# A change to a kernel

A Trainium2 kernel in raw Bass. Each change is traced through the code before it is run; then its result is given, and at the end why.

## The inputs

From the reference program:

~~~python
kernel_name = 'mk_gnn_preln_d2_gnn_r8_1e467a'
~~~

The reference program's inputs, by name, type and shape:

~~~text
x: float32 [6250, 256]
src: int32 [206250]
dst: int32 [206250]
edge_attr_2: float32 [206250, 2]
edge_attr_64: float32 [206250, 64]
L0_gnn_W_w: float32 [256, 256]
L0_gnn_We_w: float32 [64, 256]
L0_gnn_a_src: float32 [8, 32]
L0_gnn_a_dst: float32 [8, 32]
L0_gnn_a_edge: float32 [8, 32]
L1_gnn_W_forward: float32 [64, 256]
L1_gnn_W_reverse: float32 [64, 256]
L1_gnn_attn_forward: float32 [1, 4, 64]
~~~

## The kernel

This version passes the check below. Parts that the changes do not touch are left out, as marked.

~~~python
from contextlib import ExitStack
import concourse.bass as bass
from concourse import mybir
F32 = mybir.dt.float32
I32 = mybir.dt.int32
BF16 = mybir.dt.bfloat16
ALU = mybir.AluOpType
ACT = mybir.ActivationFunctionType
AX_X = mybir.AxisListType.X
P = 128
N = 6250
E = 206250
D = 256
EF = 64
EPS = 1e-5
H0, F0 = 8, 32
H1, F1 = 4, 64
RING = 4
J = 14
SB = P * J
KSB = -(-E // SB)
KSB += -KSB % RING
FRONT = KSB * SB - E
assert 0 < FRONT < SB
W = D + 8
W1 = 2 * F1 + 2 * H1
WIN = 64
MAX_WINDOWS = KSB + N // WIN + 1
NROWS = 6400
TILES = N // P
LAST0 = N - P
BIG = 1.0e30
NO_NODE = -1.0
def ge(eng, sem, value):
    if not isinstance(value, int) or value > 0:
        eng.wait_ge(sem, value)
def bc(ap, shape, *axes):
    for a in axes:
        ap = ap.unsqueeze(a)
    return ap.to_broadcast(shape)
class Chain:
    def __init__(self, eng, sem):
        self.eng, self.sem, self.base, self.n = eng, sem, 0, 0
    def start(self, base):
        self.base, self.n = base, 0
    def done(self, ins):
        self.n += 1
        ins.then_inc(self.sem, 1)
        return self.n
    def after(self, n=None):
        ge(self.eng, self.sem, self.base + (self.n if n is None else n))
def bank(nc, ctx, name, shape):
    size = 1
    for n in shape[1:]:
        size *= n
    whole = ctx.enter_context(nc.psum_tensor(name, [P, -(-size // 512) * 512], F32))
    view = whole[0:shape[0], 0:size]
    if len(shape) == 2:
        return view
    axes = "abcd"[:len(shape) - 1]
    return view.rearrange(f"p ({' '.join(axes)}) -> p {' '.join(axes)}", **dict(zip(axes, shape[1:])))
def make_identity(nc, pool, ident, sem):
    nc.gpsimd.memset(ident[:], 0.0).then_inc(sem, 1)
    pool.wait_ge(sem, 1)
    nc.gpsimd.affine_select(out=ident[:], in_=ident[:], compare_op=ALU.not_equal, fill=1.0, base=0,
                            pattern=[[-1, P]], channel_multiplier=1).then_inc(sem, 1)
def edge_tables(nc, src, dst, dst_f, src_pad, acc, adst, keep):
    with ExitStack() as ctx:
        def sb(name, shape, dt=F32):
            return ctx.enter_context(nc.sbuf_tensor(name, shape, dt))
        def sem(name):
            return ctx.enter_context(nc.semaphore(name))
        R = 125
# ... lines 74 to 86 left out
        ends_ps = ctx.enter_context(nc.psum_tensor("et_ends_ps", [P, 2 * KSB], F32))
# ... lines 88 to 98 left out
        def _(sp):
            sp.dma_start(edges[:], dst.rearrange("(p e) -> p e", p=R)).then_inc(s_dst, 16)
            sp.wait_ge(s_set, 1)
            with nc.allow_non_contiguous_dma(reason="one element per superblock"):
                body = dst[SB - FRONT:E]
                sp.dma_start(ends_i[:, 1:KSB], body.rearrange("(k e) -> k e", e=SB)[:, 0:1]
                             .rearrange("k e -> e k")).then_inc(s_ends, 16)
                sp.dma_start(ends_i[:, KSB + 1:2 * KSB], body.rearrange("(k e) -> k e", e=SB)[:, SB - 1:SB]
                             .rearrange("k e -> e k")).then_inc(s_ends, 16)
            sp.dma_start(ends_i[:, KSB:KSB + 1], dst[SB - FRONT - 1:SB - FRONT].unsqueeze(0)).then_inc(s_ends, 16)
            sp.dma_start(src_pad[FRONT:FRONT + E].rearrange("(p e) -> p e", p=R),
                         src.rearrange("(p e) -> p e", p=R)).then_inc(s_out, 16)
            sp.wait_ge(s_pads, 4)
            sp.dma_start(src_pad[0:FRONT].unsqueeze(0), pad_i[:]).then_inc(s_out, 16)
            sp.dma_start(dst_f[0:FRONT + 1].unsqueeze(0), pad_f[:]).then_inc(s_out, 16)
            sp.dma_start(dst_f[FRONT + 1 + E:FRONT + 1 + E + J + 1].unsqueeze(0), pad_f[:, 0:J + 1]).then_inc(s_out, 16)
            n_out = 4
            for a in acc:
                sp.dma_start(a.rearrange("(p r) c -> p r c", p=P),
                             bc(zero[:], [P, NROWS // P, W], 1)).then_inc(s_out, 16)
                n_out += 1
            sp.dma_start(adst[N:NROWS, :].rearrange("(p r) c -> p (r c)", p=50), zero_bf[0:50, :]).then_inc(s_out, 16)
            sp.wait_ge(s_float, 1)
            sp.dma_start(dst_f[FRONT + 1:FRONT + 1 + E].rearrange("(p e) -> p e", p=R), edges_f[:]).then_inc(s_out, 16)
            n_out += 2
            sp.wait_ge(s_out, 16 * n_out)
        @block.gpsimd
        def _(pool):
            nc.gpsimd.iota(rowid[:], pattern=[[0, 1]], base=0, channel_multiplier=1,
                           allow_small_or_imprecise_dtypes=True).then_inc(s_rowid, 1)
        @block.vector
        def _(dve):
            step = Chain(dve, s_dve)
            nc.vector.memset(ends_i[:], 0).then_inc(s_set, 1)
            nc.vector.memset(pad_f[:], NO_NODE).then_inc(s_pads, 1)
            nc.vector.memset(pad_i[:], 0).then_inc(s_pads, 1)
            nc.vector.memset(zero[:], 0.0).then_inc(s_pads, 1)
            nc.vector.memset(zero_bf[:], 0.0).then_inc(s_pads, 1)
            step.done(nc.vector.memset(ones[:], 1.0))
            step.done(nc.vector.memset(ones_row[:], 1.0))
            step.done(nc.vector.memset(keep["win_i"][:], 0))
            dve.wait_ge(s_dst, 16)
            nc.vector.tensor_copy(edges_f[:], edges[:]).then_inc(s_float, 1)
            dve.wait_ge(s_ends, 48)
            step.done(nc.vector.tensor_copy(keep["base_i"][:], ends_i[:, 0:KSB]))
            step.done(nc.vector.tensor_copy(ends_f[:], ends_i[:]))
            step.after()
            step.done(nc.vector.tensor_tensor(span_i[:, 0:KSB], ends_i[:, KSB:2 * KSB], ends_i[:, 0:KSB], ALU.subtract))
            step.after()
            step.done(nc.vector.tensor_single_scalar(span_i[:, KSB:2 * KSB], span_i[:, 0:KSB], WIN.bit_length() - 1, op=ALU.arith_shift_right))
            step.after()
            step.done(nc.vector.tensor_copy(span_f[:, 0:KSB], span_i[:, KSB:2 * KSB]))
            step.after()
            step.done(nc.vector.tensor_scalar(span_f[:, KSB:2 * KSB], span_f[:, 0:KSB], 1.0, None, ALU.add))
            step.after()
            step.done(nc.vector.tensor_tensor_scan(span_f[:, 0:KSB], ones[:], span_f[:, KSB:2 * KSB], 0.0,
                                                   ALU.mult, ALU.add))
            step.after()
            step.done(nc.vector.tensor_copy(keep["win_i"][:, 1:KSB + 1], span_f[:, 0:KSB]))
            dve.wait_ge(s_bc, 1)
            dve.wait_ge(s_rowid, 1)
            step.done(nc.vector.tensor_copy(keep["base_f"][:], ends_ps[:, 0:KSB]))
            step.after()
            step.done(nc.vector.tensor_tensor(keep["last_rel"][:], ends_ps[:, KSB:2 * KSB], keep["base_f"][:], ALU.subtract))
            step.done(nc.vector.tensor_scalar(keep["minus_node"][:], keep["base_f"][:], rowid[:, 0:1], -1.0,
                                              ALU.add, ALU.mult))
            step.after()
        @block.tensor
        def _(pe):
            pe.wait_ge(s_dve, 5)
            nc.tensor.matmul(ends_ps[:], ones_row[:], ends_f[:], start=True, stop=True).then_inc(s_bc, 1)
# ... lines 170 to 172 left out
    def step(u, s):
        for lag, fn in stages:
            t = u - lag
            if not isinstance(u, int):
                fn(t, (s - lag) % RING, t * P)
            elif 0 <= t <= TILES:
                fn(t, t % RING, t * P if t < TILES else LAST0)
# ... lines 180 to 187 left out
def use_of(t, s):
    return t // RING + 1 if isinstance(t, int) else (t - s) // RING + 1
def node_stage(nc, layer, x, acc0, x1, table, adst, weights, keep):
# ... lines 191 to 194 left out
    CH = TILES // 4
    with ExitStack() as ctx:
        def sb(name, shape, dt=F32):
            return ctx.enter_context(nc.sbuf_tensor(tag + name, shape, dt))
        def sem(name):
            return ctx.enter_context(nc.semaphore(tag + name))
        def ps(name, shape):
            return bank(nc, ctx, tag + name, shape)
# ... lines 203 to 262 left out
        STORES = 1 if second else 2
        def tiles_of(a, n):
            return a[n * CH * P:(n + 1) * CH * P, :].rearrange("(t p) c -> p t c", p=P)
        @block.sync
        def _(sp):
            for n in range(4):
                sp.dma_start(xs[:, n * CH:(n + 1) * CH, :], tiles_of(x, n)).then_inc(s_x[n], 16)
            sp.dma_start(xs[:, TILES, :], x[LAST0:N, :]).then_inc(s_x[4], 16)
            if not second:
                sp.dma_start(w_in[:], weights["W"].rearrange("(c p) n -> p c n", p=P)).then_inc(s_w, 16)
                for n, a in enumerate(("a_src", "a_dst", "a_edge")):
                    sp.dma_start(a_row[:, n, :], bc(weights[a].rearrange("h f -> (h f)"), [P, D], 0)).then_inc(s_w, 16)
                for half in range(2):
                    sp.dma_start(we[EF * half:EF * half + EF, :], weights["We"]).then_inc(s_w, 16)
            else:
                sp.dma_start(w_in[:, 0, :], weights["Wf"]).then_inc(s_w, 16)
                sp.dma_start(w_in[:, 1, :], weights["Wr"]).then_inc(s_w, 16)
                with nc.allow_non_contiguous_dma(reason="256 weights, turned"):
                    sp.dma_start(a_row[:], weights["attn"][0].rearrange("h f -> f h")).then_inc(s_w, 16)
                def load(t, s, r0):
                    ge(sp, s_low, t - RING + 1)
                    sp.dma_start(sums[s][:], acc0[bass.ds(r0, P), :]).then_inc(s_sums[s], 16)
                over_tiles(sp, [(0, load)])
                sp.wait_ge(s_new, TILES + 1)
                for n in range(4):
                    sp.dma_start(tiles_of(x1, n), xs[:, n * CH:(n + 1) * CH, :]).then_inc(s_x1, 16)
                sp.wait_ge(s_x1, 64)
                sp.dma_start(x1[LAST0:N, :], xs[:, TILES, :]).then_inc(s_x1, 16)
                sp.wait_ge(s_x1, 80)
        @block.gpsimd
        def _(pool):
            make_identity(nc, pool, ident, s_id)
        @block.vector
        def _(dve):
            V = nc.vector
            stat_c = Chain(dve, s_stat)
            def statistics(t, s):
                c, b, xt = stat_c, s % 2, xs[:, bass.ds(t, 1), :].rearrange("p o d -> p (o d)")
                c.start(3 * t)
                c.done(V.bn_stats(stats[b][:], xt))
                c.after()
                dve.sem_inc(s_gate, 1)
                c.done(V.bn_aggr(mv[b][:], stats[b][:]))
                c.after()
                c.done(V.tensor_copy(mean[:, bass.ds(t, 1)], mv[b][:, 0:1]))
                V.tensor_scalar(var_eps[:, bass.ds(t, 1)], mv[b][:, 1:2], EPS, None, ALU.add).then_inc(s_var, 1)
# ... lines 309 to 319 left out
                def divide(t, s, r0):
                    c = agg_c
                    c.start(3 * t)
                    dve.wait_ge(s_sums[s], 16 * use_of(t, s))
                    c.done(V.tensor_scalar(den[:, 0:H0], sums[s][:, D:D + H0], 1e-30, None, ALU.max))
                    c.after()
                    c.done(V.reciprocal(den[:, H0:2 * H0], den[:, 0:H0]))
                    c.after()
                    c.done(V.tensor_tensor(heads(agg[s][:]), heads(sums[s][:, 0:D]),
                                           bc(den[:, H0:2 * H0], [P, H0, F0], 2), ALU.mult))
                    c.after()
                    V.tensor_scalar(low[s][:], agg[s][:], 0.0, None, ALU.min).then_inc(s_low, 1)
                def update(t, s, r0):
                    c, xt = upd_c, xs[:, bass.ds(t, 1), :].rearrange("p o d -> p (o d)")
                    c.start(t)
                    c.done(V.scalar_tensor_tensor(part_new[:], agg[s][:], 0.0, xt, ALU.max, ALU.add))
                    dve.wait_ge(s_exp, t + 1)
                    c.after()
                    V.scalar_tensor_tensor(xt, low_exp[s][:], -1.0, part_new[:], ALU.add, ALU.add).then_inc(s_new, 1)
                    dve.wait_ge(s_new, t + 1)
                    dve.sem_inc(s_gate, 1)
                    statistics(t, s)
# ... lines 342 to 371 left out
            def normalize(t, s, r0):
                ge(dve, s_hTp, t - RING + 1)
                V.tensor_scalar(h[s][:], xs[:, bass.ds(t, 1), :].rearrange("p o d -> p (o d)"), mean[:, bass.ds(t, 1)],
                                rstd[:, bass.ds(t, 1)], ALU.subtract, ALU.mult).then_inc(s_h, 1)
# ... lines 376 to 393 left out
        def _(pe):
            pe.wait_ge(s_id, 2)
            if second:
                pe.wait_ge(s_w, 48)
                for c in range(2):
                    cs = slice(c * P, (c + 1) * P)
                    o = c * W1
                    for n in range(2):
                        nc.tensor.transpose(w_ps[:, o + n * F1:o + (n + 1) * F1], w_in[:, n, cs], ident[0:F1, 0:F1])
                        last = nc.tensor.matmul(w_ps[:, o + 2 * F1 + n * H1:o + 2 * F1 + (n + 1) * H1],
                                                w_in[:, n, cs], a_row[:], start=True, stop=True)
                    last.then_inc(s_wps, 1)
            pe.wait_ge(s_rhs, 3)
            def turn(t, s, r0):
                pe.wait_ge(s_h, t + 1)
                ge(pe, s_hT, t - 1)
                for c in range(2):
                    last = nc.tensor.transpose(hT_ps[s % 2][:, c, :], h[s][:, c * P:(c + 1) * P], ident[:])
                last.then_inc(s_hTp, 1)
            def product(t, s, r0):
                pe.wait_ge(s_hT, t + 1)
                ge(pe, s_row, t - 1)
                for c in range(2):
                    last = nc.tensor.matmul(row_ps[s % 2], hT[s][:, c, :], rhs[:, c, :], start=(c == 0), stop=(c == 1))
                last.then_inc(s_rowp, 1)
            over_tiles(pe, [(0, turn), (1, product)])
        @block.scalar
        def _(act):
            if second:
                def low_exps(t, s, r0):
                    act.wait_ge(s_low, t + 1)
                    ge(act, s_new, t - RING + 1)
                    nc.scalar.activation(low_exp[s][:], low[s][:], ACT.Exp).then_inc(s_exp, 1)
                over_tiles(act, [(0, low_exps)])
            act.wait_ge(s_var, TILES + 1)
            nc.scalar.activation(std[:], var_eps[:], ACT.Sqrt).then_inc(s_std, 1)
            def relu(t, s, r0):
                act.wait_ge(s_hTp, t + 1)
                ge(act, s_rowp, t - RING + 1)
                nc.scalar.activation(hT[s][:], hT_ps[s % 2], ACT.Relu).then_inc(s_hT, 1)
            def copy_row(t, s, r0):
                act.wait_ge(s_rowp, t + 1)
                ge(act, s_st[s], 16 * STORES * (use_of(t, s) - 1))
                nc.scalar.copy(row[s][:], row_ps[s % 2]).then_inc(s_row, 1)
            def store(t, s, r0):
                if isinstance(t, int) and t == TILES:
                    act.wait_ge(s_st[(TILES - 1) % RING], 16 * STORES * use_of(TILES - 1, (TILES - 1) % RING))
                act.wait_ge(s_row, t + 1)
                act.dma_start(table[bass.ds(r0, P), :], row[s][:, 0:width]).then_inc(s_st[s], 16)
                if not second:
                    act.wait_ge(s_parts, t + 1)
                    act.dma_start(adst[bass.ds(r0, P), :], parts[s][:]).then_inc(s_st[s], 16)
            over_tiles(act, [(0, relu), (1, copy_row), (3, store)])
            for s in range(RING):
                act.wait_ge(s_st[s], 16 * STORES * (-(-(TILES + 1 - s) // RING)))
def edge_stage(nc, layer, table, dst_f, src_pad, attr, adst, acc, keep, gmax, rings):
    first_layer = layer == 0
    H = H0 if first_layer else H1
    TW = W if first_layer else W1
    HJ = H * J
    AF = EF if first_layer else 2
    tag = f"e{layer}_"
    with ExitStack() as ctx:
        def sb(name, shape, dt=F32):
            return ctx.enter_context(nc.sbuf_tensor(tag + name, shape, dt))
        def sem(name):
            return ctx.enter_context(nc.semaphore(tag + name))
        def ps(name, shape):
            return bank(nc, ctx, tag + name, shape)
# ... lines 463 to 500 left out
        carry_ps = ps("carry_ps", [1, W])
        if first_layer:
            old = sb("old", [P, H])
            both = sb("both", [P, 2, H, J])
# ... lines 505 to 530 left out
        s_pool_setup = sem("pool_setup")
        s_idx, s_dwin, s_att, s_rows = rings
        s_go = sem("slot_granted")
        s_gate = sem("gate")
# ... lines 535 to 550 left out
        s_stored = sem("stored")
        if first_layer:
            s_dstbc = [sem(f"dst_bc_in{b}") for b in range(2)]
            s_adw = sem("adst_win_in")
# ... lines 555 to 568 left out
        SCAN = 11 if first_layer else 17
        MAX = 13 if first_layer else 6
        FRESH = 2 if first_layer else 3
        def over_superblocks(eng, stages):
            def cycle(u, s):
                for lead, fn in stages:
                    if not isinstance(u, int) or 0 <= u + lead < KSB:
                        fn(u + lead, (s + lead) % RING)
            for u in range(-max(lead for lead, _ in stages), RING):
                cycle(u, u % RING)
            with eng.Fori(1, KSB // RING - 1) as i:
                for s in range(RING):
                    cycle(RING * i + s, s)
            for u in range(KSB - RING, KSB):
                cycle(u, u % RING)
        def use(k, s, ring):
            before = 0 if first_layer else KSB // ring
            return before + (k // ring + 1 if isinstance(k, int) else (k - s) // ring + 1)
        def att_landed(k, s):
            return 16 * use(k, s, RING) + (16 * (layer + 1) if s == 0 else 0)
        def window_bounds(eng, k):
            lo = eng.value_load(keep["win_i"][0:1, bass.ds(k, 1)], min_val=0, max_val=MAX_WINDOWS)
            hi = eng.value_load(keep["win_i"][0:1, bass.ds(k + 1, 1)], min_val=1, max_val=MAX_WINDOWS)
            return lo, hi
        def window_row(eng, base, w, lo):
            return nc.s_assert_within(eng.snap(base + (w - lo) * WIN), 0, NROWS - WIN, skip_runtime_bounds_check_because=
                                      "a window begins at most WIN after its superblock's last destination")
        @block.sync
        def _(sp):
            def load(k, s):
                n = use(k, s, RING)
                e0 = SB * k
                ge(sp, s_rows[s], 16 * J * (n - 1))
                sp.dma_start(idx[s][:], src_pad[bass.ds(e0, SB)].rearrange("(p j) -> p j", p=P)).then_inc(s_idx[s], 16)
                ge(sp, s_scan, (k - RING + 1) * SCAN)
                sp.dma_start(dwin[s][:, 0:J], dst_f[bass.ds(e0, SB)].rearrange("(p j) -> p j", p=P))\
                  .then_inc(s_dwin[s], 16)
                sp.dma_start(dwin[s][:, J:J + 2], dst_f[bass.ds(e0 + J, SB)].rearrange("(p j) -> p j", p=P)[:, 0:2])\
                  .then_inc(s_dwin[s], 16)
                ge(sp, s_att_used, k - RING + 1)
                if isinstance(k, int) and k == 0:
                    p0, j0 = FRONT // J, FRONT % J
                    part = J - j0
                    sp.wait_ge(s_setup, 1)
                    sp.dma_start(att[s][p0:p0 + 1, j0:J, :], attr[0:part, :].unsqueeze(0)).then_inc(s_att[s], 16)
                    sp.dma_start(att[s][p0 + 1:P, :, :], attr[part:SB - FRONT, :].rearrange("(p j) c -> p j c", j=J))\
                      .then_inc(s_att[s], 16)
                else:
                    sp.dma_start(att[s][:], attr[bass.ds(e0 - FRONT, SB), :].rearrange("(p j) c -> p j c", j=J))\
                      .then_inc(s_att[s], 16)
            def load_dst_bc(k, s):
                ge(sp, s_dstbc_used, k - 1)
                b = s % 2
                sp.dma_start(dst_bc[b][:], bc(dst_f[bass.ds(SB * k + 1, SB)], [WIN, SB], 0)).then_inc(s_dstbc[b], 16)
            def first_adst(k, s):
                base = sp.value_load(keep["base_i"][0:1, bass.ds(k, 1)], min_val=0, max_val=N - 1)
                lo, _ = window_bounds(sp, k)
                if not isinstance(k, int) or k > 0:
                    sp.wait_ge(s_adw, (lo + k) * 16)
                sp.dma_start(adst_win[:], adst[bass.ds(base, WIN), :]).then_inc(s_adw, 16)
            def next_adst(k, s):
                base = sp.value_load(keep["base_i"][0:1, bass.ds(k, 1)], min_val=0, max_val=N - 1)
                lo, hi = window_bounds(sp, k)
                with sp.Fori(lo, hi) as w:
                    row = window_row(sp, base, w + 1, lo)
                    sp.wait_ge(s_adw, (w + (k + 1)) * 16)
                    sp.sem_inc(s_gate, 1)
                    sp.wait_ge(s_spread, w + 1)
                    sp.dma_start(adst_win[:], adst[bass.ds(row, WIN), :]).then_inc(s_adw, 16)
            over_superblocks(sp, [(RING, load)] + (
                [(RING, load_dst_bc), (RING - 1, next_adst), (RING, first_adst)] if first_layer else []))
            if first_layer:
                _, hi = window_bounds(sp, KSB - 1)
                sp.wait_ge(s_adw, (hi + KSB) * 16)
                sp.sem_inc(s_gate, 1)
        @block.gpsimd
        def _(pool):
            make_identity(nc, pool, ident, s_pool_setup)
            nc.gpsimd.iota(iota[:], pattern=[[1, WIN]], base=0, channel_multiplier=0,
                           allow_small_or_imprecise_dtypes=True).then_inc(s_pool_setup, 1)
            nc.gpsimd.iota(rowid[:], pattern=[[0, 1]], base=0, channel_multiplier=1,
                           allow_small_or_imprecise_dtypes=True).then_inc(s_pool_setup, 1)
            def gather(k, s):
                pool.wait_ge(s_idx[s], 16 * use(k, s, RING))
                ge(pool, s_msg, k - RING + 1)
                pool.sem_inc(s_go, 1)
                for j in range(J):
                    pool.indirect_dma_start(rows[s][:, j, :], None, table[:, :],
                                            bass.IndirectOffsetOnAxis(ap=idx[s][:, j:j + 1], axis=0))\
                        .then_inc(s_rows[s], 16)
            over_superblocks(pool, [(0, gather)])
            if not first_layer:
                pool.wait_ge(s_scan, KSB * SCAN)
                nc.gpsimd.partition_all_reduce(gmax[:], keep["gmax_part"][:], P, bass.bass_isa.ReduceOp.max)\
                    .then_inc(s_go, 1)
                pool.wait_ge(s_go, KSB + 1)
        @block.vector
        def _(dve):
            V = nc.vector
# ... lines 668 to 677 left out
            def scores_and_scans(k, s):
                n, b, c = use(k, s, RING), s % 2, scan
                c.start(k * SCAN)
                dw = dwin[s]
                dve.wait_ge(s_dwin[s], 32 * n)
                if not first_layer:
                    ge(dve, s_fresh, FRESH * (k - 1) + 1)
                c.done(V.tensor_scalar(drel[s][:], dw[:, 0:J + 1], keep["base_f"][:, bass.ds(k, 1)], None, ALU.subtract))
                c.done(V.tensor_copy(last_rel[s][:], keep["last_rel"][:, bass.ds(k, 1)]))
                c.done(V.tensor_scalar(headmask[:], dw[:, 1:J + 1], dw[:, 0:1], -BIG, ALU.not_equal, ALU.mult))
                c.done(V.tensor_scalar(tailmask[:], dw[:, 1:J + 1], dw[:, J + 1:J + 2], -BIG, ALU.not_equal, ALU.mult))
                c.done(V.tensor_tensor(cut[:], dw[:, 1:J + 2], dw[:, 0:J + 1], ALU.not_equal))
                c.after()
                c.done(V.tensor_scalar(link[:, 0:HJ].rearrange("p (h j) -> p h j", h=H)[:, :, 1:J],
                                       bc(cut[:, 1:J], [P, H, J - 1], 1), -BIG, None, ALU.mult))
                c.done(V.tensor_copy(edge_links[:, 0, :], headmask[:, J - 1:J].to_broadcast([P, H])))
                c.done(V.tensor_copy(edge_links[:, 1, :], tailmask[:, 0:1].to_broadcast([P, H])))
                ge(dve, s_z, 2 * k)
                dve.wait_ge(s_rows[s], 16 * J * n)
                if first_layer:
                    dve.wait_ge(s_edge_score, k + 1)
                    c.done(V.tensor_tensor(score[:], rows[s][:, :, D:D + H].rearrange("p j h -> p h j"),
                                           edge_score[b][:].rearrange("p j h -> p h j"), ALU.add))
                else:
                    dve.wait_ge(s_att[s], att_landed(k, s))
                    up = rows[s][:, :, 2 * F1:2 * F1 + 2 * H1].rearrange("p j (d h) -> p d h j", d=2)
                    c.done(V.tensor_tensor(t0[:], up[:, 0], bc(att[s][:, :, 0], hj, 1), ALU.mult))
                    c.done(V.tensor_tensor(t1[:], up[:, 1], bc(att[s][:, :, 1], hj, 1), ALU.mult))
                    c.after()
                    c.done(V.tensor_tensor(t2[:], t0[:], t1[:], ALU.add))
                    c.after()
                    c.done(V.scalar_tensor_tensor(score[:], t2[:], 0.2, t2[:], ALU.mult, ALU.max))
                c.after()
                if not first_layer:
                    if isinstance(k, int) and k == 0:
                        c.done(V.tensor_scalar(t0[:, 0, :], dw[:, 1:J + 1], NO_NODE, -BIG, ALU.is_equal, ALU.mult))
                        c.after()
                        c.done(V.tensor_tensor(t1[:], score[:], bc(t0[:, 0, :], hj, 1), ALU.add))
                        c.after()
                        c.done(V.tensor_reduce(keep["gmax_part"][:], t1[:], AX_X, ALU.max))
                    else:
                        c.done(V.tensor_reduce(kmax[:], score[:], AX_X, ALU.max))
                        c.after()
                        c.done(V.tensor_tensor(keep["gmax_part"][:], keep["gmax_part"][:], kmax[:], ALU.max))
                        c.done(V.memset(t0[:, 0, 0:1], 0.0))
                c.done(V.tensor_tensor_scan(flat(fwd), link[:, 0:HJ], flat(score), -BIG, ALU.add, ALU.max))
                c.done(V.tensor_tensor_scan(flat(bwd)[:, ::-1], link[:, 1:HJ + 1][:, ::-1], flat(score)[:, ::-1],
                                            -BIG, ALU.add, ALU.max))
                assert c.n == SCAN, (layer, c.n)
            def scans_across(k, s):
                c = high
                c.start(k * MAX)
                c.done(V.tensor_copy(fwd_T[:, 0:1], fwd_T[:, P:P + 1]))
                scan.start(k * SCAN)
                scan.after(SCAN)
                c.done(V.tensor_tensor(local[:], fwd[:], bwd[:], ALU.max))
                c.after(1)
                dve.wait_ge(s_links_T, k + 1)
                V.tensor_tensor_scan(fwd_T[:, 1:P + 1], links_T[:, 0, :], ends_ps[:, 0, :], fwd_T[:, 0:1],
                                     ALU.add, ALU.max).then_inc(s_T, 1)
                V.tensor_tensor_scan(bwd_T[:, 0:P][:, ::-1], links_T[:, 1, :][:, ::-1], ends_ps[:, 1, :][:, ::-1],
                                     -BIG, ALU.add, ALU.max).then_inc(s_T, 1)
            def maxima(k, s):
                b, c = s % 2, high
                c.start(k * MAX)
                c.n = 2
                if first_layer:
                    dve.wait_ge(s_node_score, k + 1)
                    part = lambda q: node_parts[b][:, :, q * H:(q + 1) * H].rearrange("p j h -> p h j")
                    c.done(V.tensor_tensor(node_two[:], part(0), part(1), ALU.add))
                dve.wait_ge(s_back, k + 1)
                c.done(V.tensor_tensor(from_prev[:], bc(headmask[:], hj, 1), bc(back_ps[:, 0, :], hj, 2), ALU.add))
                c.done(V.tensor_tensor(from_next[:], bc(tailmask[:], hj, 1), bc(back_ps[:, 1, :], hj, 2), ALU.add))
                if first_layer:
                    c.after(3)
                    c.done(V.tensor_tensor(node_score[:], node_two[:], part(2), ALU.add))
                    c.after(5)
                    c.done(V.tensor_tensor(across[:], from_prev[:], from_next[:], ALU.max))
                    c.after(6)
                    c.done(V.tensor_tensor(both[:, 0], score[:], node_score[:], ALU.add))
                    c.done(V.tensor_tensor(old[:], from_prev[:, :, 0], node_score[:, :, 0], ALU.add))
                    c.after(7)
                    c.done(V.tensor_tensor(top[:], across[:], local[:], ALU.max))
                    c.after(9)
                    c.done(V.scalar_tensor_tensor(old_l[:], old[:], 0.01, old[:], ALU.mult, ALU.max))
                    c.after(10)
                    c.done(V.tensor_tensor(both[:, 1], top[:], node_score[:], ALU.add))
                    c.after()
                    c.done(V.scalar_tensor_tensor(both_l[:], both[:], 0.01, both[:], ALU.mult, ALU.max))
                    c.after()
                    score_l, top_l, old_v = both_l[:, 0], both_l[:, 1], old_l[:]
                else:
                    c.after()
                    c.done(V.tensor_tensor(across[:], from_prev[:], from_next[:], ALU.max))
                    c.after()
                    c.done(V.tensor_tensor(top[:], across[:], local[:], ALU.max))
                    c.after()
                    score_l, top_l, old_v = score[:], top[:], from_prev[:, :, 0]
                assert c.n == MAX, (layer, c.n)
                ge(dve, s_exp, 2 * k)
                V.tensor_tensor(z[:], score_l, top_l, ALU.subtract).then_inc(s_z, 1)
                V.tensor_tensor(z_old[:], old_v, top_l[:, :, 0], ALU.subtract).then_inc(s_z, 1)
            def products(k, s):
                b = s % 2
                m = msg[b]
                dve.wait_ge(s_exp, 2 * k + 2)
                heads = m[:, :, 0:D].rearrange("p j (h f) -> p j h f", h=H)
                if first_layer:
                    V.tensor_tensor(heads, rows[s][:, :, 0:D].rearrange("p j (h f) -> p j h f", h=H),
                                    bc(m[:, :, D:D + H], [P, J, H, F0], 3), ALU.mult).then_inc(s_msg, 1)
                else:
                    prod = Chain(dve, s_prod)
                    prod.start(k)
                    dve.wait_ge(s_mix, 2 * J * k + 2 * J)
                    prod.done(V.tensor_tensor(mix[:], fwd_msg[b][:], rev_msg[b][:], ALU.add))
                    prod.after()
                    V.tensor_tensor(heads, bc(mix[:], [P, J, H, F1], 2), bc(m[:, :, D:D + H], [P, J, H, F1], 3),
                                    ALU.mult).then_inc(s_msg, 1)
            def carry_on(k, s):
                if isinstance(k, int) and k == 0:
                    V.memset(carry[:, 0:D], 0.0).then_inc(s_fresh, 1)
                    V.memset(carry[:, D:W], 0.0).then_inc(s_fresh, 1)
                    return
                V.tensor_tensor(carry[:, 0:D].rearrange("p (h f) -> p h f", h=H),
                                carry_ps[:, 0:D].rearrange("p (h f) -> p h f", h=H),
                                bc(fade[0:1, :], [1, H, D // H], 2), ALU.mult).then_inc(s_fresh, 1)
                V.tensor_tensor(carry[:, D:W].rearrange("p (g h) -> p g h", h=H),
                                carry_ps[:, D:W].rearrange("p (g h) -> p g h", h=H),
                                bc(fade[0:1, :], [1, 8 // H, H], 1), ALU.mult).then_inc(s_fresh, 1)
            def onehots(s, ready):
                b = s % 2
                V.tensor_tensor(onehot[b][:], bc(iota[:], [P, J, WIN], 1), bc(drel[s][:, 1:J + 1], [P, J, WIN], 2),
                                ALU.is_equal).then_inc(ready, 1)
                V.tensor_scalar(onehot_carry[b][:], iota[0:1, :], drel[s][0:1, 0:1], None, ALU.is_equal)\
                    .then_inc(ready, 1)
                V.tensor_tensor(pick_last[b][:], rowid[0:WIN, :], last_rel[s][0:WIN, :], ALU.is_equal).then_inc(ready, 1)
            def first_onehots(k, s):
                onehots(s, s_hot)
            def next_onehots(k, s):
                lo, hi = window_bounds(dve, k)
                with dve.Fori(lo, hi) as w:
                    dve.wait_ge(s_carry, w + 2)
                    V.tensor_scalar(drel[s][:], drel[s][:], -float(WIN), None, ALU.add).then_inc(s_next_hot, 1)
                    V.tensor_scalar(last_rel[s][:], last_rel[s][:], -float(WIN), None, ALU.add).then_inc(s_next_hot, 1)
                    dve.wait_ge(s_next_hot, 5 * w + 3)
                    onehots(s, s_next_hot)
                    dve.wait_ge(s_next_hot, 5 * w + 6)
            def segment_maximum(k, s):
                V.tensor_tensor(msg[s % 2][:, :, D + H:W].rearrange("p j h -> p h j"), top[:],
                                bc(cut[:, 1:J + 1], hj, 1), ALU.mult).then_inc(s_fresh, 1)
            dve.sem_inc(s_next_hot, 1)
            over_superblocks(dve, [(1, maxima)] + ([] if first_layer else [(1, segment_maximum)]) + [
                (2, scores_and_scans), (1, first_onehots), (1, products), (0, next_onehots), (1, carry_on),
                (2, scans_across)])
        @block.scalar
        def _(act):
            def node_onehots(i, b):
                act.wait_ge(s_act, i * 3 + 1)
                nc.scalar.activation(dist[:], dst_bc[b][:], ACT.Abs, bias=minus_node[:, 0:1]).then_inc(s_act, 1)
                act.wait_ge(s_act, i * 3 + 2)
                nc.scalar.activation(node_hot[:], dist[:], ACT.Relu, bias=1.0, scale=-1.0).then_inc(s_node_hot, 1)
                act.wait_ge(s_node_hot, i + 1)
                act.sem_inc(s_act, 1)
            def first_node_onehots(k, s):
                lo, _ = window_bounds(act, k)
                i, b = act.snap(lo + k), s % 2
                nc.scalar.copy(minus_node[:], keep["minus_node"][0:WIN, bass.ds(k, 1)]).then_inc(s_act, 1)
                act.wait_ge(s_dstbc[b], 16 * use(k, b, 2))
                node_onehots(i, b)
            def next_node_onehots(k, s):
                lo, hi = window_bounds(act, k)
                with act.Fori(lo, hi) as w:
                    i = act.snap(w + (k + 1))
                    act.wait_ge(s_spread, w + 1)
                    nc.scalar.activation(minus_node[:], minus_node[:], ACT.Copy, bias=-float(WIN)).then_inc(s_act, 1)
                    node_onehots(i, s % 2)
                act.sem_inc(s_dstbc_used, 1)
            def copy_att(k, s):
                act.wait_ge(s_attp, k + 1)
                ge(act, s_ae, k)
                nc.scalar.copy(att_T[:], att_ps).then_inc(s_attT, 1)
            def copy_node_parts(k, s):
                ge(act, s_z, 2 * k - 2)
                act.wait_ge(s_ad, k + 1)
                nc.scalar.copy(node_parts[s % 2][:], ad_ps).then_inc(s_node_score, 1)
            def copy_edge_score(k, s):
                act.wait_ge(s_ae, k + 1)
                nc.scalar.copy(edge_score[s % 2][:], ae_ps).then_inc(s_edge_score, 1)
            def exps(k, s):
                act.wait_ge(s_z, 2 * k + 2)
                ge(act, s_fresh, FRESH * k)
                nc.scalar.activation(msg[s % 2][:, :, D:D + H].rearrange("p j h -> p h j"), z[:], ACT.Exp)\
                    .then_inc(s_exp, 1)
                nc.scalar.activation(fade[:], z_old[:], ACT.Exp).then_inc(s_exp, 1)
            def links(k, s):
                act.wait_ge(s_ends, k + 1)
                nc.scalar.copy(links_T[:], ends_ps[:, 2:4, :]).then_inc(s_links_T, 1)
            def directed(k, s):
                b = s % 2
                act.wait_ge(s_rows[s], 16 * J * use(k, s, RING))
                ge(act, s_msg, k - 1)
                for j in range(J):
                    nc.scalar.activation(fwd_msg[b][:, j, :], rows[s][:, j, 0:F1], ACT.Copy,
                                         scale=att[s][:, j, 0:1]).then_inc(s_mix, 1)
                    nc.scalar.activation(rev_msg[b][:, j, :], rows[s][:, j, F1:2 * F1], ACT.Copy,
                                         scale=att[s][:, j, 1:2]).then_inc(s_mix, 1)
                act.wait_ge(s_mix, 2 * J * k + 2 * J)
                act.sem_inc(s_att_used, 1)
            def evacuate(k, s):
                base = act.value_load(keep["base_i"][0:1, bass.ds(k, 1)], min_val=0, max_val=N - 1)
                lo, hi = window_bounds(act, k)
                with act.Fori(lo, hi) as w:
                    row = window_row(act, base, w, lo)
                    act.wait_ge(s_mm, w + 1)
                    act.wait_ge(s_stored, 16 * w + 16)
                    act.wait_ge(s_carry, w + 1)
                    nc.scalar.copy(out_rows[:], sums_ps).then_inc(s_out, 1)
                    act.wait_ge(s_out, w + 1)
                    act.dma_start(acc[bass.ds(row, WIN), :], out_rows[:]).then_inc(s_stored, 16)
            act.sem_inc(s_stored, 16)
            over_superblocks(act, [(1, exps)] + ([(3, first_node_onehots)] if first_layer else []) + [
                (0, evacuate), (2, links)] + (
                [(3, copy_att), (3, next_node_onehots), (3, copy_node_parts), (3, copy_edge_score)]
                if first_layer else [(2, directed)]))
            _, hi = window_bounds(act, KSB - 1)
            act.wait_ge(s_stored, 16 * hi + 16)
            act.sem_inc(s_gate, 1)
        @block.tensor
        def _(pe):
            pe.wait_ge(s_pool_setup, 4)
            pe.wait_ge(s_dve_setup, 4)
            def turn_att(k, s):
                pe.wait_ge(s_att[s], att_landed(k, s))
                ge(pe, s_attT, k)
                for q in range(J // 2):
                    last = nc.tensor.transpose(att_ps[:, q, :], att[s][:, 2 * q:2 * q + 2, :].rearrange("p j c -> p (j c)"),
                                               ident[:])
                last.then_inc(s_attp, 1)
            def spread(k, s):
                flat = ad_ps.rearrange("p j h -> p (j h)")
                lo, hi = window_bounds(pe, k)
                ge(pe, s_node_score, k)
                nc.tensor.matmul(flat, zero_row[:, 0:P], zero_row[:, 0:3 * HJ], start=True, stop=False,
                                 skip_group_check=True)
                with pe.Fori(lo, hi) as w:
                    pe.wait_ge(s_node_hot, w + (k + 1))
                    pe.wait_ge(s_adw, (w + (k + 1)) * 16)
                    hot = node_hot[:].rearrange("p (e j) -> p j e", j=J)
                    for j in range(J):
                        last = nc.tensor.matmul(ad_ps[:, j, :], hot[:, j, :], adst_win[:], start=False, stop=False,
                                                skip_group_check=True)
                    last.then_inc(s_spread, 1)
                nc.tensor.matmul(flat, zero_row[:, 0:P], zero_row[:, 0:3 * HJ], start=False, stop=True,
                                 skip_group_check=True).then_inc(s_ad, 1)
            def edge_scores(k, s):
                pe.wait_ge(s_attT, k + 1)
                ge(pe, s_edge_score, k)
                for q in range(J // 2):
                    last = nc.tensor.matmul(ae_ps[:, 2 * q:2 * q + 2, :].rearrange("p j h -> p (j h)"),
                                            att_T[:, q, :], edge_w[:], start=True, stop=True)
                last.then_inc(s_ae, 1)
                pe.sem_inc(s_att_used, 1)
            def turn_ends(k, s):
                pe.wait_ge(s_scan, (k + 1) * SCAN)
                nc.tensor.transpose(ends_ps[:, 0, :], fwd[:, :, J - 1], ident[:])
                nc.tensor.transpose(ends_ps[:, 1, :], bwd[:, :, 0], ident[:])
                nc.tensor.transpose(ends_ps[:, 2, :], edge_links[:, 0, :], ident[:])
                nc.tensor.transpose(ends_ps[:, 3, :], edge_links[:, 1, :], ident[:]).then_inc(s_ends, 1)
            def turn_back(k, s):
                pe.wait_ge(s_T, 2 * k + 2)
                pe.sem_inc(s_gate, 1)
                nc.tensor.transpose(back_ps[:, 0, :], fwd_T[:, 0:P], ident[0:H, 0:H])
                nc.tensor.transpose(back_ps[:, 1, :], bwd_T[:, 1:P + 1], ident[0:H, 0:H]).then_inc(s_back, 1)
            def sum_windows(k, s):
                b = s % 2
                lo, hi = window_bounds(pe, k)
                with pe.Fori(lo, hi) as w:
                    pe.wait_ge(s_msg, k + 1)
                    pe.wait_ge(s_hot, 3 * k + 3)
                    pe.wait_ge(s_next_hot, 5 * w + 1)
                    for j in range(J):
                        nc.tensor.matmul(sums_ps, onehot[b][:, j, :], msg[b][:, j, :], start=(j == 0), stop=False)
                    pe.wait_ge(s_fresh, FRESH * k + FRESH)
                    pe.sem_inc(s_gate, 1)
                    nc.tensor.matmul(sums_ps, onehot_carry[b][:], carry[:], start=False, stop=True).then_inc(s_mm, 1)
                    pe.wait_ge(s_out, w + 1)
                    pe.sem_inc(s_gate, 1)
                    nc.tensor.matmul(carry_ps, pick_last[b][:], out_rows[:], start=True, stop=True).then_inc(s_carry, 1)
            pe.sem_inc(s_carry, 1)
            over_superblocks(pe, [(0, sum_windows), (2, turn_ends)] + (
                [(3, turn_att), (3, spread), (3, edge_scores), (2, turn_back)] if first_layer else [(2, turn_back)]))
def final_stage(nc, x1, acc, gmax, out):
    with ExitStack() as ctx:
        def sb(name, shape, dt=F32):
            return ctx.enter_context(nc.sbuf_tensor("f_" + name, shape, dt))
        def sem(name):
            return ctx.enter_context(nc.semaphore("f_" + name))
        x_in = [sb(f"x{s}", [P, D]) for s in range(RING)]
        sums = [sb(f"sums{s}", [P, W]) for s in range(RING)]
        y = [sb(f"y{s}", [P, D]) for s in range(RING)]
        gap = [sb(f"gap{s}", [P, H1]) for s in range(RING)]
        gap_exp = [sb(f"gap_exp{s}", [P, H1]) for s in range(RING)]
        den = sb("den", [P, 2 * H1])
        agg = sb("agg", [P, D])
        s_in = [sem(f"in{s}") for s in range(RING)]
        s_gap = sem("gap_ready")
        s_exp = sem("exp_ready")
        s_dve = sem("steps")
        s_y = sem("y_ready")
        s_st = [sem(f"stored{s}") for s in range(RING)]
        block = ctx.enter_context(nc.Block())
        @block.sync
        def _(sp):
            def load(t, s, r0):
                ge(sp, s_y, t - RING + 1)
                sp.dma_start(x_in[s][:], x1[bass.ds(r0, P), :]).then_inc(s_in[s], 16)
                sp.dma_start(sums[s][:], acc[bass.ds(r0, P), :]).then_inc(s_in[s], 16)
            over_tiles(sp, [(0, load)])
        @block.vector
        def _(dve):
            c = Chain(dve, s_dve)
            heads = lambda ap: ap.rearrange("p (h f) -> p h f", h=H1)
            def gaps(t, s, r0):
                dve.wait_ge(s_in[s], 32 * use_of(t, s))
                nc.vector.tensor_tensor(gap[s][:], gmax[:], sums[s][:, D + H1:W], ALU.subtract).then_inc(s_gap, 1)
            def add(t, s, r0):
                c.start(3 * t)
                dve.wait_ge(s_exp, t + 1)
                c.done(nc.vector.scalar_tensor_tensor(den[:, 0:H1], gap_exp[s][:], 1e-10, sums[s][:, D:D + H1],
                                                      ALU.mult, ALU.add))
                c.after()
                c.done(nc.vector.reciprocal(den[:, H1:2 * H1], den[:, 0:H1]))
                c.after()
                c.done(nc.vector.tensor_tensor(heads(agg[:]), heads(sums[s][:, 0:D]),
                                               bc(den[:, H1:2 * H1], [P, H1, F1], 2), ALU.mult))
                c.after()
                ge(dve, s_st[s], 16 * (use_of(t, s) - 1))
                nc.vector.tensor_tensor(y[s][:], agg[:], x_in[s][:], ALU.add).then_inc(s_y, 1)
            over_tiles(dve, [(0, gaps), (1, add)])
        @block.scalar
        def _(act):
            def gap_exps(t, s, r0):
                act.wait_ge(s_gap, t + 1)
                ge(act, s_y, t - RING + 1)
                nc.scalar.activation(gap_exp[s][:], gap[s][:], ACT.Exp).then_inc(s_exp, 1)
            def store(t, s, r0):
                act.wait_ge(s_y, t + 1)
                if isinstance(t, int) and t == TILES:
                    act.wait_ge(s_st[(TILES - 1) % RING], 16 * use_of(TILES - 1, (TILES - 1) % RING))
                act.dma_start(out[bass.ds(r0, P), :], y[s][:]).then_inc(s_st[s], 16)
            over_tiles(act, [(0, gap_exps), (2, store)])
            for s in range(RING):
                act.wait_ge(s_st[s], 16 * (-(-(TILES + 1 - s) // RING)))
def gnn_kernel(nc, x, src, dst, edge_attr_2, edge_attr_64, W_w, We_w, a_src, a_dst, a_edge, W_forward, W_reverse,
               attn_forward, out):
    table0 = nc.dram_tensor("table0", [N, W], F32).ap()
    table1 = nc.dram_tensor("table1", [N, W1], F32).ap()
    adst = nc.dram_tensor("adst", [NROWS, 3 * H0], BF16).ap()
    acc0 = nc.dram_tensor("acc0", [NROWS, W], F32).ap()
    acc1 = nc.dram_tensor("acc1", [NROWS, W], F32).ap()
    x1 = nc.dram_tensor("x1", [N, D], F32).ap()
    dst_f = nc.dram_tensor("dst_f", [KSB * SB + J + 2], F32).ap()
    src_pad = nc.dram_tensor("src_pad", [KSB * SB], I32).ap()
    with ExitStack() as ctx:
        def sb(name, shape, dt=F32):
            return ctx.enter_context(nc.sbuf_tensor(name, shape, dt))
        keep = {
            "base_i": sb("base_i", [1, KSB], I32), "win_i": sb("win_i", [1, KSB + 1], I32),
            "base_f": sb("base_f", [P, KSB]), "last_rel": sb("last_rel_all", [P, KSB]),
            "minus_node": sb("minus_node_all", [P, KSB]), "edge_w": sb("edge_w", [P, 2 * H0]),
            "gmax_part": sb("gmax_part", [P, H1]),
        }
        gmax = sb("gmax", [P, H1])
        rings = [[ctx.enter_context(nc.semaphore(f"{name}_in{s}")) for s in range(RING)]
                 for name in ("idx", "dwin", "att", "rows")]
        edge_tables(nc, src, dst, dst_f, src_pad, (acc0, acc1), adst, keep)
        node_stage(nc, 0, x, None, None, table0, adst,
                   {"W": W_w, "We": We_w, "a_src": a_src, "a_dst": a_dst, "a_edge": a_edge}, keep)
        edge_stage(nc, 0, table0, dst_f, src_pad, edge_attr_64, adst, acc0, keep, gmax, rings)
        node_stage(nc, 1, x, acc0, x1, table1, None, {"Wf": W_forward, "Wr": W_reverse, "attn": attn_forward}, keep)
        edge_stage(nc, 1, table1, dst_f, src_pad, edge_attr_2, None, acc1, keep, gmax, rings)
        final_stage(nc, x1, acc1, gmax, out)
_INS = ['x', 'src', 'dst', 'edge_attr_2', 'edge_attr_64', 'L0_gnn_W_w', 'L0_gnn_We_w', 'L0_gnn_a_src', 'L0_gnn_a_dst',
        'L0_gnn_a_edge', 'L1_gnn_W_forward', 'L1_gnn_W_reverse', 'L1_gnn_attn_forward']
_OUTS = [((6250, 256), 'float32')]
def kernel(**inputs):
    import numpy as _np
    import concourse.bacc as _bacc
    from concourse import mybir as _mybir
    from concourse.bass_utils import run_bass_kernel_spmd as _run
    nc = _bacc.Bacc("TRN2", target_bir_lowering=False, num_devices=1)
    arrays, args = {}, []
    for name in _INS:
        a = _np.ascontiguousarray(inputs[name])
        arrays[f"in_{name}_dram"] = a
        args.append(nc.dram_tensor(f"in_{name}_dram", a.shape, _mybir.dt.from_np(a.dtype), kind="ExternalInput").ap())
    for i, (shape, dtype) in enumerate(_OUTS):
        dt = _mybir.dt.from_np(_np.dtype(dtype))
        args.append(nc.dram_tensor(f"out_{i}_dram", shape, dt, kind="ExternalOutput").ap())
    gnn_kernel(nc, *args)
    r = _run(nc, [arrays], core_ids=[0])
    got = tuple(r.results[0][f"out_{i}_dram"] for i in range(len(_OUTS)))
    return got[0]
~~~

## The check

Each version is built for the chip and then run in the instruction-level simulator with its race detector on. The run must end, and the outputs must be finite and agree with the reference within bounds. A version can fail by a data race, a semaphore race, a deadlock, NaN or inf, wrong values, a read of memory that it has not written, or a refusal by the build. The simulator fills memory that was never written with NaN and refuses most reads of bytes that still belong to an earlier tile.

## Change 1, to the kernel above

~~~diff
--- before.py
+++ after.py
@@ -895,10 +895,10 @@
                     act.wait_ge(s_out, w + 1)
                     act.dma_start(acc[bass.ds(row, WIN), :], out_rows[:]).then_inc(s_stored, 16)
             act.sem_inc(s_stored, 16)
-            over_superblocks(act, [(1, exps)] + ([(3, first_node_onehots)] if first_layer else []) + [
-                (0, evacuate), (2, links)] + (
+            over_superblocks(act, [(1, exps), (3, first_node_onehots) if first_layer else (2, directed),
+                                   (0, evacuate), (2, links)] + (
                 [(3, copy_att), (3, next_node_onehots), (3, copy_node_parts), (3, copy_edge_score)]
-                if first_layer else [(2, directed)]))
+                if first_layer else []))
             _, hi = window_bounds(act, KSB - 1)
             act.wait_ge(s_stored, 16 * hi + 16)
             act.sem_inc(s_gate, 1)
@@ -906,6 +906,11 @@
         def _(pe):
             pe.wait_ge(s_pool_setup, 4)
             pe.wait_ge(s_dve_setup, 4)
+            bounds = {}
+            def sum_bounds(k, s):
+                bounds["sum"] = window_bounds(pe, k)
+            def spread_bounds(k, s):
+                bounds["spread"] = window_bounds(pe, k)
             def turn_att(k, s):
                 pe.wait_ge(s_att[s], att_landed(k, s))
                 ge(pe, s_attT, k)
@@ -915,7 +920,7 @@
                 last.then_inc(s_attp, 1)
             def spread(k, s):
                 flat = ad_ps.rearrange("p j h -> p (j h)")
-                lo, hi = window_bounds(pe, k)
+                lo, hi = bounds["spread"]
                 ge(pe, s_node_score, k)
                 nc.tensor.matmul(flat, zero_row[:, 0:P], zero_row[:, 0:3 * HJ], start=True, stop=False,
                                  skip_group_check=True)
@@ -950,7 +955,7 @@
                 nc.tensor.transpose(back_ps[:, 1, :], bwd_T[:, 1:P + 1], ident[0:H, 0:H]).then_inc(s_back, 1)
             def sum_windows(k, s):
                 b = s % 2
-                lo, hi = window_bounds(pe, k)
+                lo, hi = bounds["sum"]
                 with pe.Fori(lo, hi) as w:
                     pe.wait_ge(s_msg, k + 1)
                     pe.wait_ge(s_hot, 3 * k + 3)
@@ -964,8 +969,9 @@
                     pe.sem_inc(s_gate, 1)
                     nc.tensor.matmul(carry_ps, pick_last[b][:], out_rows[:], start=True, stop=True).then_inc(s_carry, 1)
             pe.sem_inc(s_carry, 1)
-            over_superblocks(pe, [(0, sum_windows), (2, turn_ends)] + (
-                [(3, turn_att), (3, spread), (3, edge_scores), (2, turn_back)] if first_layer else [(2, turn_back)]))
+            over_superblocks(pe, ([(3, spread_bounds)] if first_layer else []) + [
+                (0, sum_bounds), (1, turn_back), (0, sum_windows), (2, turn_ends)] + (
+                [(3, turn_att), (3, spread), (3, edge_scores)] if first_layer else []))
 def final_stage(nc, x1, acc, gmax, out):
     with ExitStack() as ctx:
         def sb(name, shape, dt=F32):
~~~

### Trace

1. The hunks, in order.
   - ACT stage list. For layer 0 it expands to the same list as before. For layer 1 it goes from `exps, evacuate, links, directed` to `exps, directed, evacuate, links`, with leads 1, 2, 0, 2. It touches `att`, `rows`, `fwd_msg`, `rev_msg`, `s_mix` and `s_att_used`.
   - PE `bounds` dictionary and two loaders: registers read from `win_i`.
   - `spread` takes `bounds["spread"]`.
   - `sum_windows` takes `bounds["sum"]`.
   - PE stage list: bounds are loaded first, and `turn_back` moves from lead 2 at the end of the cycle to lead 1 ahead of `sum_windows`. It touches `back_ps`, `s_T`, `s_back` and `s_gate`.

2. ACT list, layer 0. The new literal is `[exps, first_node_onehots, evacuate, links]` plus the four lead-3 stages, exactly as before. Nothing moves there, so this part closes.

3. PE order. The old cycle u ended with `turn_back(u+2)`, and cycle u+1 began with `sum_windows(u+1)`. The new cycle u+1 runs `turn_back(u+2)` and then `sum_windows(u+1)`.
   - First trips: k=0 ran at the end of u=-2 and now runs at the start of u=-1, with no other PE matmul or transpose between.
   - Middle trip: `turn_back(10)` stands between `edge_scores(11)` and `sum_windows(9)` in layer 0, in both versions.
   - Last: KSB is ceil(206250/1792)=116, already a multiple of 4. k=115 moves from the end of u=113 to the start of u=114, which is in range.
   
   The maximum lead stays 3 in layer 0 and 2 in layer 1. The relative order of PE matmuls and transposes is unchanged. `s_back` still gets one increment per k, and the wait `pe.wait_ge(s_T, 2 * k + 2)` stays. This closes.

4. Bounds. Could a stale pair be used? `spread_bounds` and `spread` share lead 3, and `sum_bounds` and `sum_windows` share lead 0. The `0 <= u + lead < KSB` test therefore admits each pair together.
   - Inside the Fori, each of the four unrolled cycles emits its loads before its uses.
   - At u=113, spread would be k=116, and both of its functions are skipped.
   - `win_i` is written only in `edge_tables` and has columns 0 to 116. `k + 1` reaches 116 at most.
   
   Two more register values stay live across `sum_windows`. The printed code shows no limit that this reaches. Separate dictionary keys prevent aliasing.

5. ACT, layer 1: does `directed` still meet its waits? For k=u+2 it waits `s_rows[s]` at `16 * J * use(k, s, RING)` and `s_msg` at k-1=u+1.
   - `products(u)` supplies the latter and runs in DVE cycle u-1. It needs `s_exp` 2u+2 from `exps(u)` (ACT cycle u-1) and `s_mix` 28u+28 from `directed(u)` (ACT cycle u-2).
   - The DVE work ahead of it, `next_onehots(u-2)` and `maxima(u)`, needs `evacuate(u-2)` and `turn_back(u)`. The ACT queue is past cycle u-1 by then.
   - `links(u)` ran in ACT cycle u-2.
   - The gather of rows u+2 needs `s_msg` u-1.
   
   No cycle of waits forms.

6. The message buffers. `fwd_msg[b]` and `rev_msg[b]` are overwritten for k only after `s_msg >= k-1`, so `products(k-2)` has finished. Its read of both, `prod.done(... fwd_msg[b][:], rev_msg[b][:] ...)`, completes before `s_msg` is incremented. This closes.

7. Reuse of `att`. `directed(k)` may now finish before DVE's `scores_and_scans(k)` reads `att[s]`. Could `s_att_used` then let the load of k+4 overwrite it early? In `load`, SP passes `ge(sp, s_scan, (k - RING + 1) * SCAN)` before it issues the att DMA. For block k+4 that is (k+1)*17, which covers every scan step of block k, the two multiplications by `att` included. This WAR closes on `s_scan`, not on `s_att_used`.

8. Arrival of `att`. `directed` reads `scale=att[s][:, j, 0:1]` and `scale=att[s][:, j, 1:2]`. Which wait orders these after the DMA with `.then_inc(s_att[s], 16)`? The function has no `s_att` wait. Before the change, ACT ran `links(k)` directly ahead of `directed(k)`:
   - `act.wait_ge(s_ends, k + 1)` follows PE's `turn_ends(k)`;
   - that follows `pe.wait_ge(s_scan, (k + 1) * SCAN)`;
   - the scan steps follow DVE's `dve.wait_ge(s_att[s], att_landed(k, s))`.
   
   So the arrival came to ACT through `links(k)`. The change puts `links(u+2)` two stages after `directed(u+2)`.

9. Does another path carry it?
   - `exps(u+1)` waits `s_z` 2u+4, set by `maxima(u+1)`. In DVE cycle u, `maxima(u+1)` stands before `scores_and_scans(u+2)`, where the att wait is. Not covered.
   - `s_msg >= u+1` comes from DVE cycle u-1, which is earlier still.
   - ACT's previous stage, `links(u+1)`, covers the att of block u+1, another slot.
   - `s_rows[s]`: the Pool gather waits `s_idx[s]` and `s_msg`. SP issues the idx DMA for k, then two dwin DMAs, then att. Gathers can complete with att in flight.
   
   Sharing the SP queue gives no help. The Trainium skill's DMA page states that two DMAs through one engine are not ordered and that only the full completion semaphore shows the data has landed. Here idx is even issued ahead of att, so idx landing says nothing about att.

10. Numbers for layer 1. At u=-2, `directed(0)` is the first ACT stage that runs. `s_rows[0]` must reach 16*14*use, with use = 116//4+1 = 30, so 6720. Its `s_msg` bound is -1, which emits no wait. DVE waits `att_landed(0, 0)` = 16*30+32 = 512; ACT waits nothing on `s_att[0]`. Both partial DMAs into `att[0]` are unordered with the 28 activations. The clearing that `sp.wait_ge(s_setup, 1)` guards for slot 0 is in lines left out, and its order with ACT cannot be judged. At u=10, `directed(12)` reads slot 0 with only `s_rows[0]` and `s_msg >= 11`. The `s_msg` chain goes through `products(10)`, and DVE reached `scores_and_scans(11)` before it, covering att of 11 only. At u=113, `directed(115)` reads slot 3 in the same way.

11. Could a lagging ACT close it? A late arrival of ACT would make the values right in time, but it adds no semaphore edge. The 14 gathers probably outlast the att load, so numbers may even come out correct. The DMA write and the ACT read of `att[s]` remain unordered, and the race detector is on.

12. Weighing. The PE rearrangement keeps its order and the bounds pair up. No wait cycle appears, and buffer reuse is covered by `s_scan`, `s_att_used` and `s_msg`. The fault is the RAW on `att[s]` in layer 1, present on every superblock because no wait orders it. It stands ahead of any wrong value from stale attributes. The forecast is a data race between the SP-issued att load and ACT's scale reads.

Verdict before the run: it fails with a data race (chance of passing: 4 in 100).

### Result

The version failed with a data race.

~~~text
RaceCondition: Single-core race (core 0)
READ(e1_att0) without proper synchronization with prior op WRITE(e1_att0) which is DVE instruction #5600, but this READ is only synchronized with DVE instructions through #5595.
Prior Instruction I-9393 : DVE Memset out=[dt.float32@e1_att0_set:[[28, 128], [1, 28]]] mode=Const constant=0  update:S[e1_setup]++1
Current Instruction I-10792 : ACT Activation wait:S[rows_in0]>=6720 out=[dt.float32@e1_fwd_msg0_set:[[896, 128], [1, 64]]] in=[dt.float32@e1_rows0_set:[[1904, 128], [1, 64]], 0, dt.float32@e1_att0_set:[[28, 128], [1, 1]], 0] func=ActivationFunctionType.Copy  update:S[e1_fwd_rev_ready]++1
~~~

## Trying a fix

Steps 8 to 10 found it. I-10792 is `directed(0)`: its only printed wait, `rows_in0>=6720`, orders nothing on `e1_att0`. The detector names the earlier writer, the DVE memset I-9393, #5600, while ACT is synchronized only through #5595. The repair waits for `att_landed(k, s)` in `directed`.

~~~diff
--- before.py
+++ after.py
@@ -875,4 +875,5 @@
             def directed(k, s):
                 b = s % 2
+                act.wait_ge(s_att[s], att_landed(k, s))
                 act.wait_ge(s_rows[s], 16 * J * use(k, s, RING))
                 ge(act, s_msg, k - 1)
~~~

The count is 512 for block 0, so both partial loads have landed. SP issued them after `s_setup` reached 1, which brings in memset I-9393. Later increments of `s_att[s]` follow `s_scan` and `s_att_used`, hence this wait. The load of block k needs only `directed(k-4)` and scans of k-4, so no wait cycle forms. A fault hidden later in layer 1 is the remaining risk, judged small because buffer reuse keeps its waits. Chance of passing: 93 in 100.

The patched version passed the check.

The run confirms that one wait in `directed` cures the fault; the patched version was not run on a chip. It adds only the order that the read needs and keeps the whole of the change: `directed` still stands ahead of `evacuate` and `links`. The forecast's "needs only `directed(k-4)` and scans of k-4" is too narrow: `load` also waits by `ge(sp, s_rows[s], 16 * J * (n - 1))`. No other printed `att` reader lacks its wait.

## Why change 1 failed

The message gives the deciding rule: a read needs synchronization with the prior write. The Trainium skill's DMA page adds that only the full count shows that the data landed. Before the change, `links(k)` ahead of `directed(k)` protected these lines. On a chip stale attributes could be read in any superblock of layer 1, and the values come out right only where the load of `att` happens to land before ACT reads it.

The trace in hindsight. Step 8 decided it. Step 12 names "the SP-issued att load" as the racing write, while the message names the DVE memset; both lack the same edge. Step 9 says "ACT's previous stage, `links(u+1)`"; in cycle u the stage just before `directed(u+2)` is `exps(u+1)`, and `links(u+1)` ran in the cycle before. The conclusion there stands.

Step 10's doubt about the clearing, which rested on left-out lines, is settled: it was unordered with ACT. The patched version keeps the bounds and `turn_back` moves and passes, so steps 3 and 4 hold for this check.

To carry over. When a stage is moved ahead of another on one engine, list every buffer it reads or writes and check that, for each, a wait, an explicit drain or a chain of these that still stands before it orders the earlier accesses it depends on (PE's own matmuls and transposes aside), because the stage it overtook may have carried the only ordering, as here with the load and the setup write.
